# A change to a kernel

A Trainium2 kernel in raw Bass. Each change is traced through the code before it is run; then its result is given, and at the end why.

## The inputs

From the reference program:

~~~python
kernel_name = 'mk_flamingo_gated_d2_seqx_r8_7586e9'
~~~

The reference program's inputs, by name, type and shape:

~~~text
x: float32 [64, 64, 256]
ctx_512: float32 [64, 64, 64]
g_xattn: float32 [2]
g_ffn: float32 [2]
L0_ffn_gate_w: float32 [1024, 256]
L0_ffn_gate_b: float32 [1024]
L0_ffn_val_w: float32 [1024, 256]
L0_ffn_val_b: float32 [1024]
L0_ffn_out_w: float32 [256, 1024]
L0_ffn_out_b: float32 [256]
L1_xattn_Wq: float32 [2048, 256]
L1_xattn_w_kc_q: float32 [16, 128, 192]
L1_xattn_w_kc_kv: float32 [16, 128, 64]
L1_xattn_W_qr: float32 [16, 192, 64]
L1_xattn_W_kr: float32 [16, 64, 64]
L1_xattn_Wo: float32 [256, 2048]
L1_ffn_gate_w: float32 [8, 256]
L1_ffn_gate_b: float32 [8]
L1_ffn_bias: float32 [8]
L1_ffn_w1: float32 [8, 176, 256]
L1_ffn_b1: float32 [8, 176]
L1_ffn_w2: float32 [8, 256, 176]
L1_ffn_b2: float32 [8, 256]
~~~

## The kernel

This version passes the check below. Parts that the changes do not touch are left out, as marked.

~~~python
from contextlib import ExitStack
import numpy as np
import concourse.bass as bass
from concourse import mybir
ALU = mybir.AluOpType
ACT = mybir.ActivationFunctionType
AX = mybir.AxisListType
F32 = mybir.dt.float32
F16 = mybir.dt.float16
BF16 = mybir.dt.bfloat16
P = 128
BATCH, SEQ, D = 64, 64, 256
TILES = BATCH * SEQ // P
CD = 64
EPS = 1e-5
HID = 1024
HEADS1 = 16
KD, CQ, RR = 128, 192, 64
PAIRS1 = HEADS1 // 2
EXPERTS, EH = 8, 176
EB = EXPERTS * EH // P
ROUND0 = 1536.0
MAGIC = float(2 ** 23 + 0x6600)
S_Q = 2.0 ** 6
S_X = 2.0 ** 8
S_K = 2.0 ** 4
S_A = 2.0 ** 8
S_L = 2.0 ** 6
S_P = 8.0
S_R = 2.0 ** 20
S_C = 2.0 ** 6
S_B = 2.0 ** 6
S_W1 = 2.0 ** 6
S_H = 2.0 ** 6
S_W2 = 2.0 ** 6
BIG = float(1.5 * 2 ** 23)
def tiles_loop(eng, depth, stages):
    def iteration(n, parity, static):
        for lag, stage in stages:
            t = n - lag
            if static and not 0 <= t < TILES:
                continue
            stage(t, (parity - lag) % 2, (not static) or t >= 2)
    first = depth + 2 + depth % 2
    for n in range(first):
        iteration(n, n % 2, True)
    with eng.Fori(first, TILES - 1, 2) as n:
        iteration(n, 0, False)
        iteration(n + 1, 1, False)
    for n in range(TILES, TILES + depth):
        iteration(n, n % 2, True)
def build(nc, d, out, last_phase=4):
    with ExitStack() as ctx:
        def sb(name, shape, dt=F32):
            return ctx.enter_context(nc.sbuf_tensor(name, shape, dt))
        def sem(name):
            return ctx.enter_context(nc.semaphore(name))
# ... lines 58 to 91 left out
        before = sb("before", [P, 8, 8])
        b2s = sb("b2s", [EXPERTS, D])
        sel3 = sb("sel3", [24, EB, P], BF16)
        ARENA = 17 * 1024 + 256
        arena = sb("arena", [P, ARENA])
        bank = [ctx.enter_context(nc.psum_tensor(f"bank{i}", [P, 512], F32)) for i in range(8)]
        class Arena:
            def __init__(self):
                self.at = 0
# ... lines 101 to 115 left out
            def __init__(self, ph, mem, scale):
                self.scale = scale
                self.base = ph * TILES
                self.stat, self.mv, self.ve, self.rs = (
                    mem.take([2, 6]), mem.take([2, 2]), mem.take([2, 1]), mem.take([2, 1]))
                self.out = mem.take([2, D])
        passed = sem("passed")
        def held(eng, s, value):
            eng.wait_ge(s, value)
            eng.sem_inc(passed, 1)
        def stats(v, ln, t, p):
            v.bn_stats(ln.stat[:, p, :], xs[:, t, :]).then_inc(ln.bn, 1)
            held(v, ln.bn, ln.base + t + 1)
            v.bn_aggr(ln.mv[:, p, :], ln.stat[:, p, :]).then_inc(ln.agg, 1)
            v.wait_ge(ln.agg, ln.base + t + 1)
            v.tensor_scalar(ln.ve[:, p, :], ln.mv[:, p, 1:2], EPS, ln.scale ** -2, ALU.add, ALU.mult).then_inc(ln.var, 1)
        def rstd(g, ln, t, p):
            g.wait_ge(ln.var, ln.base + t + 1)
            g.tensor_tensor(ln.rs[:, p, :], ln.ve[:, p, :], half[:, :], ALU.pow).then_inc(ln.rstd, 1)
        def normalise(v, ln, t, p):
            v.wait_ge(ln.rstd, ln.base + t + 1)
            dst, src = ln.out[:, p, :], xs[:, t, :]
            if ln is ln1:
                dst = dst.rearrange("n (g k i) -> n k g i", k=8, g=4)
                src = src.rearrange("n (k g i) -> n k g i", k=8, g=4)
            v.tensor_scalar(dst, src, ln.mv[:, p, 0:1], ln.rs[:, p, :], ALU.subtract, ALU.mult).then_inc(ln.xn, 1)
# ... lines 142 to 185 left out
        N_CONST = 16 * len(const_loads)
        N_X = 16 * 3
# ... lines 188 to 222 left out
        ln3 = Norm(2, m3, S_X)
# ... lines 224 to 248 left out
        D3 = 5
# ... lines 250 to 279 left out
        def _(sp):
# ... lines 281 to 293 left out
            def pair_weights(i, p, used):
                if used:
                    sp.wait_ge(m_be, i - 1)
                    sp.wait_ge(m_ae, i - 1)
                hs2 = bass.ts(i, 2)
                sp.dma_start(wq_in[:, p], d["Wq"][hs2].rearrange("h k i -> k h i")).then_inc(m_ld[p], 16)
                sp.dma_start(cq_in[:, p], d["Cq"][hs2].rearrange("h k q -> k h q")).then_inc(m_ld[p], 16)
                for h in range(2):
                    sp.dma_start(dq_in[:, p, h], d["Dq"][bass.ts(i, 2)][h].rearrange("(c q) r -> q c r", q=96)).then_inc(m_ld[p], 16)
                sp.dma_start(et_in[:, p], d["ET"][hs2].rearrange("h r i -> r h i")).then_inc(m_ld[p], 16)
                sp.dma_start(ckv_in[:, p], d["Ckv"][hs2].rearrange("h k i -> k h i")).then_inc(m_ld[p], 16)
                sp.dma_start(wo_in[:, p], d["WoT"][hs2].rearrange("h k o -> k h o")).then_inc(m_ld[p], 16)
# ... lines 306 to 312 left out
            if last_phase >= 3:
                sp.wait_ge(f_x, TILES)
                def context(t, p, used):
                    if used:
                        sp.wait_ge(l_k2, t - 1)
                        sp.wait_ge(l_k1, t - 1)
                    for r in range(2):
                        rows = slice(64 * r, 64 * r + 64)
                        src = d["ctxT"][:, bass.ts(t, 2), :]
                        src2 = d["ctxTs"][:, bass.ts(t, 2), :]
                        sp.dma_start(kin[rows, p, 0], src).then_inc(l_kin[p], 16)
                        sp.dma_start(kin[rows, p, 1], src2).then_inc(l_kin[p], 16)
# ... lines 325 to 331 left out
            else:
                def store(t, p, used):
                    sp.wait_ge(e_x, t + 1)
                    sp.dma_start(out[bass.ts(t, P), :], xs[:, t, :]).then_inc(e_out, 16)
                tiles_loop(sp, 0, [(0, store)])
            sp.wait_ge(e_out, 16 * TILES)
        @block.gpsimd
        def _(g):
# ... lines 340 to 348 left out
            def a_keys(t, p, used):
                if used:
                    g.wait_ge(a_s, 4 * t - 4)
                src = khT[:, bass.ts(t, 2), :]
                g.tensor_tensor(kA[:, p], src.unsqueeze(2).broadcast_to([P, 2, 8, SEQ]),
                                kvmask[:, :].unsqueeze(1).unsqueeze(3).broadcast_to([P, 2, 8, SEQ]), ALU.mult).then_inc(a_kx, 1)
                src = klT[:, bass.ts(t, 2), :]
                g.tensor_tensor(kB[:, p], src.unsqueeze(2).broadcast_to([P, 2, 8, SEQ]),
                                lomask[:, :, :].unsqueeze(3).broadcast_to([P, 2, 8, SEQ]), ALU.mult).then_inc(a_kb, 1)
            def a_values(t, p, used):
                if used:
                    held(g, a_pv, t - 1)
                g.tensor_tensor(vx[:, p].rearrange("t n (k i) -> t n k i", k=2)[:, :, :, 0:8],
                                ctx2[:, bass.ts(t, 2), :].rearrange("t b (n k i) -> t (b n) k i", n=4, k=2),
                                rowhalf[:, :].unsqueeze(1).unsqueeze(3).broadcast_to([P, 8, 2, 8]),
                                ALU.mult).then_inc(a_vx, 1)
# ... lines 365 to 367 left out
            if last_phase >= 3:
                g.wait_ge(f_x, TILES)
                def twice(x, n):
                    return x.unsqueeze(2).broadcast_to([P, 2, 2, n])
                def table(x, n):
                    return x.unsqueeze(1).broadcast_to([P, 2, 2, n])
# ... lines 374 to 409 left out
        def _(a):
# ... lines 411 to 414 left out
            for j in range(6):
# ... lines 416 to 420 left out
                else:
                    m = j - 4
                    dst = wow[:, 4 * m:4 * m + 4, :]
                a.activation(dst, src if j < 4 else src.rearrange("p (c i) -> p c i", c=4), ACT.Copy).then_inc(q_ev, 1)
            def pair_evac(i, p, used):
                for h in range(2):
                    a.wait_ge(m_y, 2 * i + h + 1)
                    a.activation(ysb[:, h, :, :], bank[0][0:96, :].rearrange("q (c i) -> q c i", c=2), ACT.Copy).then_inc(m_ye, 1)
                    a.wait_ge(m_z, 2 * i + h + 1)
                    a.activation(zsb[:, h, :], bank[1][0:RR, 0:D], ACT.Copy).then_inc(m_ze, 1)
                a.wait_ge(m_a, i + 1)
                a.activation(wA[:, 0, :, bass.ts(i, P)], bank[2][:, 0:2 * P].rearrange("p (c n) -> p c n", c=2),
                             ACT.Copy, scale=S_A).then_inc(m_ah, 1)
                a.wait_ge(m_b, i + 1)
                a.activation(wB[:, 0, i, :], bank[3][:, 0:D], ACT.Copy, scale=S_B).then_inc(m_bh, 1)
# ... lines 436 to 441 left out
            def a_nmax(t, p, used):
                a.wait_ge(a_mt, t + 1)
                if used:
                    held(a, a_s, 4 * t - 4)
                a.activation(qB[64:80, p].rearrange("p b g n -> p b (g n)"),
                             bank[3][0:16, 0:2 * P].unsqueeze(1).broadcast_to([16, 2, 2 * P]),
                             ACT.Copy, scale=-1.0 / (S_Q * S_K)).then_inc(a_nm, 1)
            def a_exps(t, p, used):
                if used:
                    held(a, a_pv, t - 1)
                for j in range(4):
                    a.wait_ge(a_s, 4 * t + j + 1)
                    a.activation(PT1[:, p, j], bank[4 + j % 2][:, :], ACT.Exp, scale=8.0 ** -0.5 / (S_Q * S_K)).then_inc(a_exp, 1)
            def a_qevac(t, p, used):
                a.wait_ge(a_qt, t + 1)
                if used:
                    held(a, a_s, 4 * t - 4)
                src = bank[0][0:64, :].rearrange("p (g b n) -> p g b n", g=4, b=2)
                a.activation(qA[0:64, p].rearrange("p b g n -> p g b n"), src, ACT.Copy).then_inc(a_qe, 1)
                a.wait_ge(a_qe, 2 * t + 1)
                a.activation(qB[0:64, p], qA[0:64, p], ACT.Copy).then_inc(a_qe, 1)
            tiles_loop(a, D1, [(3, a_nmax), (3, a_exps), (1, a_qevac)])
            if last_phase >= 2:
                a.wait_ge(a_x, TILES)
                def f_xevac(t, p, used):
                    a.wait_ge(f_tr, t + 1)
                    if used:
                        held(a, f_vp, 2 * t - 2)
                    a.activation(xqT[:, p], bank[0][:, 0:P].bitcast(F16).rearrange("p (c n) -> p c n", c=2),
                                 ACT.Copy, bias=-ROUND0).then_inc(f_xe, 1)
                def f_silu(t, p, used):
                    a.wait_ge(f_g, 2 * t + 2)
                    if used:
                        held(a, f_h, t - 1)
                    a.activation(sil[:, p], gate[:, p], ACT.Silu).then_inc(f_sil, 1)
                def f_hevac(t, p, used):
                    a.wait_ge(f_ht, t + 1)
                    if used:
                        held(a, f_o, t - 1)
                    a.activation(hqT[:, p], bank[5][:, :].bitcast(F16).rearrange("p (c n) -> p c n", c=8),
                                 ACT.Copy, bias=-ROUND0).then_inc(f_he, 1)
                tiles_loop(a, D2, [(3, f_hevac), (2, f_silu), (1, f_xevac)])
            if last_phase >= 3:
                a.wait_ge(f_x, TILES)
                def l_tevac(t, p, used):
                    a.wait_ge(l_tr, t + 1)
                    if used:
                        held(a, l_qa, 2 * t - 2)
                    a.activation(xT3[:, p, 0], bank[0][:, 0:2 * P].rearrange("p (c n) -> p c n", c=2), ACT.Copy).then_inc(l_te, 1)
                def l_qevac(j):
                    def f(t, p, used):
                        if used and j == 0:
                            held(a, l_s, 2 * t - 2)
                        a.wait_ge(l_qa, 2 * t + j + 1)
                        a.activation(qa[:, p, 0, 4 * j:4 * j + 4], bank[1][:, :].rearrange("p (c n) -> p c n", c=4),
                                     ACT.Copy, scale=S_L / (S_X * S_A)).then_inc(l_qe, 1)
                    return f
                def l_nmax(t, p, used):
                    a.wait_ge(l_mt, t + 1)
                    if used:
                        held(a, l_s, 2 * t - 2)
                    a.activation(nm3[:, p], bank[3][0:16, 0:P], ACT.Copy, scale=-1.0, bias=S_P * S_L * S_K).then_inc(l_nm, 1)
                def l_exps(b):
                    def f(t, p, used):
                        a.wait_ge(l_s, 2 * t + b + 1)
                        if used:
                            held(a, l_pl, 2 * t + b - 1)
                        elif t:
                            a.wait_ge(l_pl, 2 * t + b - 1)
                        a.activation(PTf[:, b], bank[4][:, :], ACT.Exp, scale=1.0 / (S_L * S_K)).then_inc(l_exp, 1)
                        if used and b == 0:
                            held(a, l_pv, 2 * t - 2)
                        a.wait_ge(l_exp, 2 * t + b + 1)
                        a.activation(PT3[:, p, 0, b], PTf[:, b], ACT.Copy).then_inc(l_ph, 1)
                    return f
                def l_revac(b):
                    def f(t, p, used):
                        a.wait_ge(l_rb, 2 * t + b + 1)
                        if used:
                            held(a, l_c, 2 * t + b - 1)
                        elif t:
                            a.wait_ge(l_c, 2 * t + b - 1)
                        a.activation(rb3[:, b], bank[6][:, :], ACT.Copy).then_inc(l_re, 1)
                    return f
                def l_chigh(b):
                    def f(t, p, used):
                        if used and b == 0:
                            held(a, l_o, t - 1)
                        a.wait_ge(l_c, 2 * t + b + 1)
                        a.activation(cT[:, p, 0, :, 64 * b:64 * b + 64], cf[:, p, b].rearrange("p (k n) -> p k n", k=8),
                                     ACT.Copy).then_inc(l_ch, 1)
                    return f
                tiles_loop(a, D3, [(2, l_qevac(0)), (3, l_nmax), (4, l_revac(0)), (3, l_exps(0)), (4, l_revac(1)),
                                   (1, l_tevac), (4, l_chigh(0)), (2, l_qevac(1)), (3, l_exps(1)), (4, l_chigh(1))])
            if last_phase >= 4:
                a.wait_ge(l_x, TILES)
                def e_tevac(t, p, used):
                    a.wait_ge(e_tr, t + 1)
                    if used:
                        held(a, e_h, 3 * t - 3)
                    a.activation(xT4[:, p, 0], bank[0][:, 0:2 * P].rearrange("p (c n) -> p c n", c=2), ACT.Copy).then_inc(e_te, 1)
                def e_tanh(t, p, used):
                    a.wait_ge(e_rk, t + 1)
                    if used:
                        held(a, e_cc, 6 * t - 11)
                    a.activation(th4[:, p], dif4[:, p], ACT.Tanh).then_inc(e_th, 1)
                def e_ctev(t, p, used):
                    a.wait_ge(e_ct, t + 1)
                    if used:
                        held(a, e_y, t - 1)
                    a.activation(cT16[:, p], bank[2][0:24, 0:P // 2].bitcast(BF16), ACT.Copy)
                    a.activation(cTf[:, p], bank[2][0:8, P:2 * P], ACT.Copy, scale=S_H * S_W2).then_inc(e_cte, 1)
                def e_silu(c):
                    def f(t, p, used):
                        j0, j1 = CHUNKS4[c]
                        if used and c == 0:
                            held(a, e_hf, 3 * t - 3)
                        a.wait_ge(e_h, 3 * t + c + 1)
                        for j in range(j0, j1):
                            last = a.activation(sh4[:, p, j * P:(j + 1) * P], bank[3 + (p + c) % 2][:, (j - j0) * P:(j - j0 + 1) * P],
                                                ACT.Silu, bias=b1c[:, j:j + 1], scale=1.0 / (S_X * S_W1))
                        last.then_inc(e_sl, 1)
                    return f
                tiles_loop(a, D4, [(2, e_tevac), (3, e_silu(0)), (3, e_ctev), (3, e_silu(1)), (3, e_silu(2)), (2, e_tanh)])
        @block.tensor
        def _(pe):
# ... lines 568 to 571 left out
            for j in range(6):
# ... lines 573 to 575 left out
                if j < 4:
                    k, m = j // 2, j % 2
                    pe.wait_ge(q_bf, k + 1)
                    for c in range(8):
                        last = pe.transpose(dst[:, c * P:(c + 1) * P], wqb[:, c * D + m * P:c * D + (m + 1) * P], idb[:, :])
                else:
                    m = j - 4
                    pe.wait_ge(q_bf, 3)
# ... lines 584 to 588 left out
            def pair_products(i, p, used):
                pe.wait_ge(m_ld[p], 56 * i + (112 - 56 * p))
                for h in range(2):
                    if used:
                        held(pe, m_ye, 2 * i + h)
                    elif i + h:
                        pe.wait_ge(m_ye, 2 * i + h)
                    for c in range(2):
# ... lines 597 to 604 left out
                if used:
                    held(pe, m_ae, i)
                elif i:
                    pe.wait_ge(m_ae, i)
                for h in range(2):
# ... lines 610 to 613 left out
                if used:
                    held(pe, m_be, i)
                elif i:
                    pe.wait_ge(m_be, i)
                for h in range(2):
# ... lines 619 to 627 left out
            def a_trans(t, p, used):
                held(pe, ln1.xn, ln1.base + t + 1)
                if used:
                    held(pe, a_qe, 2 * t)
                    held(pe, a_ql, t)
                elif t:
                    pe.wait_ge(a_qe, 2 * t)
                    pe.wait_ge(a_ql, t)
                q = ln1.out[:, p, :].rearrange("n (g c) -> n g c", g=4)
                for g in range(4):
                    last = pe.transpose(bank[0][0:64, g * P:(g + 1) * P], q[:, g], idf[:, :])
                last.then_inc(a_qt, 1)
            def a_pass1(t, p, used):
                held(pe, a_qe, 2 * t + 1)
                held(pe, a_kx, t + 1)
                for j in range(4):
                    b, gp = j // 2, j % 2
                    if used:
                        held(pe, a_mx, 4 * t + j - 1)
                    elif 4 * t + j >= 2:
                        pe.wait_ge(a_mx, 4 * t + j - 1)
                    pe.matmul(bank[1 + j % 2][:, :], qA[0:64, p, b, 2 * gp:2 * gp + 2, :].rearrange("p g n -> p (g n)"),
                              kA[0:64, p, b].rearrange("p k n -> p (k n)"), start=True, stop=True).then_inc(a_p1, 1)
            def a_maxT(t, p, used):
                held(pe, a_mx, 4 * t + 4)
                if used:
                    held(pe, a_nm, t)
                elif t:
                    pe.wait_ge(a_nm, t)
                for gp in range(2):
                    last = pe.transpose(bank[3][0:16, gp * P:(gp + 1) * P], mx1[:, p, gp, :], idf[:, :])
                last.then_inc(a_mt, 1)
# ... lines 660 to 678 left out
            def a_sums(t, p, used):
# ... lines 680 to 692 left out
                last.then_inc(a_pv, 1)
            tiles_loop(pe, D1, [(3, a_maxT), (4, a_sums), (3, a_scores), (2, a_pass1), (1, a_trans)])
            if last_phase >= 2:
                pe.wait_ge(a_x, TILES)
                def f_trans(t, p, used):
                    held(pe, f_xm, t + 1)
                    if used:
                        held(pe, f_xe, t)
                    elif t:
                        pe.wait_ge(f_xe, t)
                    q = xm[:, p, :].bitcast(F16).rearrange("p (n two) -> p n two", two=2)[:, :, 0]
                    dst = bank[0][:, 0:P].bitcast(F16)
                    for c in range(2):
                        last = pe.transpose(dst[:, c * P:(c + 1) * P], q[:, c * P:(c + 1) * P], id16[:, :])
                    last.then_inc(f_tr, 1)
                def f_prod(t, p, used):
                    held(pe, f_xe, t + 1)
                    for j in range(4):
                        done, made = (f_g, f_gp) if j < 2 else (f_v, f_vp)
                        if used:
                            held(pe, done, 2 * t)
                        elif t:
                            pe.wait_ge(done, 2 * t)
                        for c in range(2):
                            last = pe.matmul(bank[1 + j][:, :], xqT[:, p, c, :], wgv[:, c, j * 512:(j + 1) * 512],
                                             start=(c == 0), stop=(c == 1))
                        last.then_inc(made, 1)
                def f_htrans(t, p, used):
                    held(pe, f_hm, t + 1)
                    if used:
                        held(pe, f_he, t)
                    elif t:
                        pe.wait_ge(f_he, t)
                    q = hm[:, p, :].bitcast(F16).rearrange("p (n two) -> p n two", two=2)[:, :, 0]
                    dst = bank[5][:, :].bitcast(F16)
                    for c in range(8):
                        last = pe.transpose(dst[:, c * P:(c + 1) * P], q[:, c * P:(c + 1) * P], id16[:, :])
                    last.then_inc(f_ht, 1)
                def f_outp(t, p, used):
                    held(pe, f_he, t + 1)
                    if used:
                        held(pe, f_y, t)
                    elif t:
                        pe.wait_ge(f_y, t)
                    for c in range(8):
                        last = pe.matmul(bank[6][:, 0:D], hqT[:, p, c, :], wow[:, c, :], start=(c == 0), stop=(c == 7))
                    last.then_inc(f_o, 1)
                tiles_loop(pe, D2, [(4, f_outp), (3, f_htrans), (2, f_prod), (1, f_trans)])
            if last_phase >= 3:
                pe.wait_ge(f_x, TILES)
                def l_trans(t, p, used):
                    held(pe, ln3.xn, ln3.base + t + 1)
                    if used:
                        held(pe, l_te, t)
                        held(pe, l_tl, t)
                    elif t:
                        pe.wait_ge(l_te, t)
                        pe.wait_ge(l_tl, t)
                    for c in range(2):
                        last = pe.transpose(bank[0][:, c * P:(c + 1) * P], ln3.out[:, p, c * P:(c + 1) * P], idf[:, :])
                    last.then_inc(l_tr, 1)
                def l_query(j):
                    def f(t, p, used):
                        if j == 0:
                            held(pe, l_te, t + 1)
                            held(pe, l_tl, t + 1)
                        for done in (l_qe, l_ql):
                            if used:
                                held(pe, done, 2 * t + j)
                            elif 2 * t + j:
                                pe.wait_ge(done, 2 * t + j)
                        for k in range(4):
                            pair = 4 * j + k
                            for n, (wp, xp, c) in enumerate((wp, xp, c) for wp, xp in ((0, 0), (0, 1), (1, 0)) for c in range(2)):
                                last = pe.matmul(bank[1][:, k * P:(k + 1) * P], wA[:, wp, c, pair * P:(pair + 1) * P],
                                                 xT3[:, p, xp, c, :], start=(n == 0), stop=(n == 5))
                        last.then_inc(l_qa, 1)
                    return f
                def l_pass1(j):
                    def f(t, p, used):
                        held(pe, l_qe, 2 * t + j + 1)
                        if j == 0:
                            held(pe, l_kb, 2 * t + 1)
                        if used:
                            held(pe, l_mx, 2 * t + j)
                        elif 2 * t + j:
                            pe.wait_ge(l_mx, 2 * t + j)
                        for b in range(2):
                            for k in range(4):
                                last = pe.matmul(bank[2][64 * b:64 * b + 64, k * P:(k + 1) * P],
                                                 qa[:, p, 0, 4 * j + k, 64 * b:64 * b + 64], kbd[:, p, 0, b], start=True, stop=True)
                        last.then_inc(l_p1, 1)
                    return f
                def l_maxT(t, p, used):
                    held(pe, l_mx, 2 * t + 2)
                    for done in (l_nm, l_rc):
                        if used:
                            held(pe, done, t)
                        elif t:
                            pe.wait_ge(done, t)
                    pe.transpose(bank[3][0:16, 0:P], mx3[:, p], idf[:, :]).then_inc(l_mt, 1)
                def l_scores(b):
                    def f(t, p, used):
                        if b == 0:
                            held(pe, l_nm, t + 1)
                            held(pe, l_kb, 2 * t + 2)
                            held(pe, l_ql, 2 * t + 2)
                        if used:
                            held(pe, l_exp, 2 * t + b)
                        elif 2 * t + b:
                            pe.wait_ge(l_exp, 2 * t + b)
                        dst = bank[4][:, :].rearrange("p (k n) -> p k n", k=8)
                        for n, (kp, qp) in enumerate(((0, 0), (0, 1), (1, 0))):
                            pe.matmul(dst, kbd[:, p, kp, b], qa[:, p, qp, :, 64 * b:64 * b + 64], start=(n == 0), stop=False)
                        for k in range(PAIRS1):
                            last = pe.matmul(bank[4][:, 64 * k:64 * k + 64], sel1[:, k, :], nm3[:, p, 64 * b:64 * b + 64],
                                             start=False, stop=(k == PAIRS1 - 1))
                        last.then_inc(l_s, 1)
                    return f
                def l_sums(t, p, used):
                    held(pe, l_ph, 2 * t + 2)
                    held(pe, l_pl, 2 * t + 2)
                    for b in range(2):
                        for n, (k, pp) in enumerate((k, pp) for k in range(PAIRS1) for pp in range(2)):
                            last = pe.matmul(bank[3][0:16, P + 64 * b:P + 64 * b + 64], cnt[:, k, :], PT3[:, p, pp, b, 64 * k:64 * k + 64],
                                             start=(n == 0), stop=(n == 2 * PAIRS1 - 1))
                    last.then_inc(l_sum, 1)
                def l_recips(b):
                    def f(t, p, used):
                        if b == 0:
                            held(pe, l_rh, t + 1)
                            held(pe, l_rl, t + 1)
                        if used:
                            held(pe, l_re, 2 * t + b)
                        elif 2 * t + b:
                            pe.wait_ge(l_re, 2 * t + b)
                        for k in range(PAIRS1):
                            last = pe.matmul(bank[6][:, 64 * k:64 * k + 64], selr[:, k, :], rr3[:, p, 64 * b:64 * b + 64],
                                             start=True, stop=True)
                        last.then_inc(l_rb, 1)
                    return f
                def l_weighted(b):
                    def f(t, p, used):
                        if b == 0:
                            held(pe, l_vb, 2 * t + 2)
                        if used:
                            held(pe, l_c, 2 * t + b)
                        elif 2 * t + b:
                            pe.wait_ge(l_c, 2 * t + b)
                        for n, (vp, pp) in enumerate(((0, 0), (0, 1), (1, 0))):
                            last = pe.matmul(bank[5][:, :], vbd[:, p, vp, b], PT3[:, p, pp, b], start=(n == 0), stop=(n == 2))
                        last.then_inc(l_pv, 1)
                    return f
                def l_outp(part):
                    def f(t, p, used):
                        if part == 0:
                            held(pe, l_ch, 2 * t + 2)
                            held(pe, l_cl, 2 * t + 2)
                            if used:
                                held(pe, l_x, t)
                            elif t:
                                pe.wait_ge(l_x, t)
                        for k in range(4 * part, 4 * part + 4):
                            for n, (cp, wp) in enumerate(((0, 0), (0, 1), (1, 0))):
                                last = pe.matmul(bank[7][:, 0:D], cT[:, p, cp, k, :], wB[:, wp, k, :],
                                                 start=(k == 0 and n == 0), stop=(k == PAIRS1 - 1 and n == 2))
                        if part == 1:
                            last.then_inc(l_o, 1)
                    return f
                tiles_loop(pe, D3, [(2, l_query(0)), (4, l_sums), (3, l_maxT), (5, l_outp(0)), (5, l_outp(1)),
                                    (4, l_recips(0)), (3, l_scores(0)), (2, l_pass1(0)), (4, l_weighted(0)),
                                    (4, l_recips(1)), (1, l_trans), (2, l_query(1)), (4, l_weighted(1)),
                                    (3, l_scores(1)), (2, l_pass1(1))])
            if last_phase >= 4:
                pe.wait_ge(l_x, TILES)
                def e_trans(t, p, used):
                    held(pe, ln4.xn, ln4.base + t + 1)
                    for done in (e_te, e_tl):
                        if used:
                            held(pe, done, t)
                        elif t:
                            pe.wait_ge(done, t)
                    for c in range(2):
                        last = pe.transpose(bank[0][:, c * P:(c + 1) * P], ln4.out[:, p, c * P:(c + 1) * P], idf[:, :])
                    last.then_inc(e_tr, 1)
                def e_score(t, p, used):
                    held(pe, e_te, t + 1)
                    held(pe, e_tl, t + 1)
                    if used:
                        held(pe, e_s1, t)
                    elif t:
                        pe.wait_ge(e_s1, t)
                    for n, (xp, wp, c) in enumerate((xp, wp, c) for xp, wp in ((0, 0), (0, 1), (1, 0)) for c in range(2)):
                        last = pe.matmul(bank[1][:, 0:8], xT4[:, p, xp, c, :], gw16[:, wp, c, :], start=(n == 0), stop=(n == 5))
                    last.then_inc(e_sc, 1)
                def e_combT(t, p, used):
                    held(pe, e_cc, 6 * t + 6)
                    if used:
                        held(pe, e_cte, t)
                    elif t:
                        pe.wait_ge(e_cte, t)
                    pe.transpose(bank[2][0:24, 0:P // 2].bitcast(BF16), cpart[:, p], idb[:, :])
                    pe.transpose(bank[2][0:8, P:2 * P], comb[:, p], idf[:, :]).then_inc(e_ct, 1)
                def e_hid(c):
                    def f(t, p, used):
                        j0, j1 = CHUNKS4[c]
                        if used:
                            held(pe, e_sl, 3 * t + c - 1)
                        elif 3 * t + c >= 2:
                            pe.wait_ge(e_sl, 3 * t + c - 1)
                        for j in range(j0, j1):
                            for n, (wp, xp, k) in enumerate((wp, xp, k) for wp, xp in ((0, 0), (0, 1), (1, 0)) for k in range(2)):
                                last = pe.matmul(bank[3 + (p + c) % 2][:, (j - j0) * P:(j - j0 + 1) * P], w1T[:, wp, k, j * P:(j + 1) * P],
                                                 xT4[:, p, xp, k, :], start=(n == 0), stop=(n == 5))
                        last.then_inc(e_h, 1)
                    return f
                def e_spread(c):
                    def f(t, p, used):
                        j0, j1 = CHUNKS4[c]
                        if c == 0:
                            held(pe, e_cte, t + 1)
                        if used:
                            held(pe, e_hf, 3 * t + c - 1)
                        elif 3 * t + c >= 2:
                            pe.wait_ge(e_hf, 3 * t + c - 1)
                        for j in range(j0, j1):
                            last = pe.matmul(bank[5 + (p + c) % 2][:, (j - j0) * P:(j - j0 + 1) * P], sel3[:, j, :], cT16[:, p],
                                             start=True, stop=True)
                        last.then_inc(e_cb2, 1)
                    return f
                def e_outp(t, p, used):
                    held(pe, e_hs, t + 1)
                    if used:
                        held(pe, e_x, t)
                    elif t:
                        pe.wait_ge(e_x, t)
                    for n, (j, hp, wp) in enumerate((j, hp, wp) for j in range(EB) for hp, wp in ((0, 0), (0, 1), (1, 0))):
                        pe.matmul(bank[7][:, 0:D], hs[:, p, hp, j * P:(j + 1) * P], w2T[:, wp, j, :], start=(n == 0), stop=False)
                    pe.matmul(bank[7][:, 0:D], cTf[:, p], b2s[:, :], start=False, stop=True).then_inc(e_y, 1)
                tiles_loop(pe, D4, [(2, e_trans), (3, e_hid(0)), (3, e_hid(1)), (3, e_combT), (3, e_spread(0)), (3, e_spread(1)), (2, e_score),
                                    (3, e_hid(2)), (3, e_spread(2)), (4, e_outp)])
        @block.vector
        def _(v):
# ... lines 936 to 967 left out
            def pair_evac(i, p, used):
                v.wait_ge(m_ah, i + 1)
                v.scalar_tensor_tensor(wA[:, 1, :, bass.ts(i, P)], bank[2][:, 0:2 * P].rearrange("p (c n) -> p c n", c=2),
                                       S_A, wA[:, 0, :, bass.ts(i, P)], ALU.mult, ALU.subtract).then_inc(m_ae, 1)
                v.wait_ge(m_bh, i + 1)
                v.scalar_tensor_tensor(wB[:, 1, i, :], bank[3][:, 0:D], S_B, wB[:, 0, i, :], ALU.mult, ALU.subtract).then_inc(m_be, 1)
# ... lines 974 to 984 left out
            v.wait_ge(w_lo, 2)
            def norm_of(ln, guard):
                def f(t, p, used):
                    if used:
                        guard(t)
                    normalise(v, ln, t, p)
                return f
            def a_max(t, p, used):
                if used:
                    held(v, a_mt, t - 1)
                for j in range(4):
                    b, gp = j // 2, j % 2
                    v.wait_ge(a_p1, 4 * t + j + 1)
                    v.tensor_reduce(mx1[:, p, gp, 8 * b:8 * b + 8], bank[1 + j % 2][:, :].rearrange("p (k n) -> p k n", k=8),
                                    AX.X, ALU.max).then_inc(a_mx, 1)
            def a_qlow(t, p, used):
                v.wait_ge(a_qe, 2 * t + 1)
                if used:
                    held(v, a_s, 4 * t - 4)
                v.tensor_tensor(qA[64:128, p].rearrange("p b g n -> p g b n"),
                                bank[0][0:64, :].rearrange("p (g b n) -> p g b n", g=4, b=2),
                                qA[0:64, p].rearrange("p b g n -> p g b n"), ALU.subtract).then_inc(a_ql, 1)
            def a_final(t, p, used):
                o = bank[6][:, 0:288].rearrange("p (h i) -> p h i", h=32)
                v.wait_ge(a_pv, t + 1)
                v.reciprocal(rec1[:, p], o[:, :, 8:9]).then_inc(a_rec, 1)
                v.wait_ge(a_rec, t + 1)
                v.tensor_tensor(att1[:, p], o[:, :, 0:8], rec1[:, p].broadcast_to([P, 32, 8]), ALU.mult).then_inc(a_att, 1)
                v.wait_ge(a_att, t + 1)
                v.scalar_tensor_tensor(xs[:, t, :], att1[:, p].rearrange("p h i -> p (h i)"), gT[:, 0:1], xs[:, t, :],
                                       ALU.mult, ALU.add).then_inc(a_x, 1)
            tiles_loop(v, D1, [(4, a_final), (0, lambda t, p, u: stats(v, ln1, t, p)),
                               (1, norm_of(ln1, lambda t: held(v, a_qt, t - 1))), (2, a_max), (1, a_qlow)])
            if last_phase >= 2:
                v.wait_ge(a_x, TILES)
                v.wait_ge(q_ev, 6)
                def f_quant(t, p, used):
                    v.wait_ge(ln2.xn, ln2.base + t + 1)
                    v.tensor_reduce(gx[:, p, 0:1], ln2.out[:, p, :], AX.X, ALU.max, apply_absolute_value=True).then_inc(f_ab, 1)
                    v.wait_ge(f_ab, t + 1)
                    v.tensor_scalar(gx[:, p, 1:2], gx[:, p, 0:1], 1e-5, 1.0 / 127.0, ALU.max, ALU.mult).then_inc(f_c1, 1)
                    v.wait_ge(f_c1, t + 1)
                    v.reciprocal(gx[:, p, 2:3], gx[:, p, 1:2]).then_inc(f_c2, 1)
                    v.tensor_scalar(sg[:, p, :], gam[:, 0:2], gx[:, p, 1:2], None, ALU.mult).then_inc(f_sc, 1)
                    v.wait_ge(f_c2, t + 1)
                    if used:
                        held(v, f_tr, t - 1)
                    v.tensor_scalar(xm[:, p, :], ln2.out[:, p, :], gx[:, p, 2:3], MAGIC, ALU.mult, ALU.add).then_inc(f_xm, 1)
                def f_gv(t, p, used):
                    if used:
                        held(v, f_sil, t - 1)
                    v.wait_ge(f_sc, t + 1)
                    for k, (made, done, dst) in enumerate(((f_gp, f_g, gate), (f_vp, f_v, val))):
                        for j in range(2):
                            v.wait_ge(made, 2 * t + j + 1)
                            v.scalar_tensor_tensor(dst[:, p, j * 512:(j + 1) * 512], bank[1 + 2 * k + j][:, :], sg[:, p, k:k + 1],
                                                   bgv[:, k, j * 512:(j + 1) * 512], ALU.mult, ALU.add).then_inc(done, 1)
                def f_hidden(t, p, used):
                    v.wait_ge(f_sil, t + 1)
# ... lines 1044 to 1056 left out
                def f_final(t, p, used):
                    v.wait_ge(f_o, t + 1)
                    v.scalar_tensor_tensor(yb[:, p], bank[6][:, 0:D], gh[:, p, 3:4], bo[:, :], ALU.mult, ALU.add).then_inc(f_y, 1)
                    v.wait_ge(f_y, t + 1)
                    v.scalar_tensor_tensor(xs[:, t, :], yb[:, p], gT[:, 2:3], xs[:, t, :], ALU.mult, ALU.add).then_inc(f_x, 1)
                tiles_loop(v, D2, [(4, f_final), (2, f_gv), (0, lambda t, p, u: stats(v, ln2, t, p)),
                                   (1, norm_of(ln2, lambda t: None)), (1, f_quant), (2, f_hidden)])
            if last_phase >= 3:
                v.wait_ge(f_x, TILES)
                v.wait_ge(g_done, 4)
                for p in range(2):
                    v.memset(rr3[:, p], 0.0).then_inc(l_z, 1)
                v.wait_ge(l_z, 2)
                def l_max(j):
                    def f(t, p, used):
                        if used and j == 0:
                            held(v, l_mt, t - 1)
                        v.wait_ge(l_p1, 2 * t + j + 1)
                        v.tensor_reduce(mx3[:, p, 8 * j:8 * j + 8], bank[2][:, :].rearrange("p (k n) -> p k n", k=8),
                                        AX.X, ALU.max).then_inc(l_mx, 1)
                    return f
                def l_tlow(t, p, used):
                    v.wait_ge(l_te, t + 1)
                    v.tensor_tensor(xT3[:, p, 1], bank[0][:, 0:2 * P].rearrange("p (c n) -> p c n", c=2), xT3[:, p, 0],
                                    ALU.subtract).then_inc(l_tl, 1)
                def l_qlow(j):
                    def f(t, p, used):
                        v.wait_ge(l_qe, 2 * t + j + 1)
                        v.scalar_tensor_tensor(qa[:, p, 1, 4 * j:4 * j + 4].rearrange("p k n -> p (k n)"), bank[1][:, :],
                                               S_L / (S_X * S_A), qa[:, p, 0, 4 * j:4 * j + 4].rearrange("p k n -> p (k n)"),
                                               ALU.mult, ALU.subtract).then_inc(l_ql, 1)
                    return f
                def l_plow(b):
                    def f(t, p, used):
                        v.wait_ge(l_ph, 2 * t + b + 1)
                        v.tensor_tensor(PT3[:, p, 1, b], PTf[:, b], PT3[:, p, 0, b], ALU.subtract).then_inc(l_pl, 1)
                    return f
                def l_rsum(t, p, used):
                    v.wait_ge(l_sum, t + 1)
                    v.reciprocal(rs3[:, p], bank[3][0:16, P:2 * P]).then_inc(l_rc, 1)
                    v.wait_ge(l_rc, t + 1)
                    if used:
                        held(v, l_rb, 2 * t - 2)
                    v.tensor_scalar(rr3[0:16, p], rs3[:, p], S_R, None, ALU.mult).then_inc(l_rh, 1)
                    v.wait_ge(l_rh, t + 1)
                    v.scalar_tensor_tensor(rr3[32:48, p], rs3[:, p], S_R, rr3[0:16, p], ALU.mult, ALU.subtract).then_inc(l_rl, 1)
                def l_context(b):
                    def f(t, p, used):
                        v.wait_ge(l_re, 2 * t + b + 1)
                        v.wait_ge(l_pv, 2 * t + b + 1)
                        v.scalar_tensor_tensor(cf[:, p, b], bank[5][:, :], S_C / (S_R * S_K), rb3[:, b],
                                               ALU.mult, ALU.mult).then_inc(l_c, 1)
                    return f
                def l_clow(b):
                    def f(t, p, used):
                        v.wait_ge(l_ch, 2 * t + b + 1)
                        half_b = slice(64 * b, 64 * b + 64)
                        v.tensor_tensor(cT[:, p, 1, :, half_b], cf[:, p, b].rearrange("p (k n) -> p k n", k=8),
                                        cT[:, p, 0, :, half_b], ALU.subtract).then_inc(l_cl, 1)
                    return f
                def l_final(t, p, used):
                    v.wait_ge(l_o, t + 1)
                    v.scalar_tensor_tensor(xs[:, t, :], bank[7][:, 0:D], g3s[:, 0:1], xs[:, t, :], ALU.mult, ALU.add).then_inc(l_x, 1)
                tiles_loop(v, D3, [(2, l_qlow(0)), (0, lambda t, p, u: stats(v, ln3, t, p)),
                                   (1, norm_of(ln3, lambda t: held(v, l_tr, t - 1))), (4, l_rsum), (5, l_final),
                                   (3, l_plow(0)), (2, l_max(0)), (4, l_context(0)), (1, l_tlow), (4, l_clow(0)),
                                   (2, l_qlow(1)), (4, l_context(1)), (2, l_max(1)), (3, l_plow(1)), (4, l_clow(1))])
            if last_phase >= 4:
                v.wait_ge(l_x, TILES)
                def e_route(t, p, used):
                    v.wait_ge(e_sc, t + 1)
                    v.scalar_tensor_tensor(sc4[:, p], bank[1][:, 0:8], 1.0 / (S_X * S_W1), gb8[:, 0, :], ALU.mult, ALU.add).then_inc(e_s1, 1)
                    v.wait_ge(e_s1, t + 1)
                    sj = sc4[:, p].unsqueeze(1).broadcast_to([P, 8, 8])
                    se = sc4[:, p].unsqueeze(2).broadcast_to([P, 8, 8])
                    v.tensor_tensor(gt[:, p], sj, se, ALU.is_gt).then_inc(e_rt, 1)
                    v.tensor_tensor(eq[:, p], sj, se, ALU.is_equal).then_inc(e_rt, 1)
                    v.wait_ge(e_rt, 7 * t + 2)
                    v.tensor_tensor(eq[:, p], eq[:, p], before[:, :, :], ALU.mult).then_inc(e_rt, 1)
                    v.wait_ge(e_rt, 7 * t + 3)
                    v.tensor_tensor(gt[:, p], gt[:, p], eq[:, p], ALU.add).then_inc(e_rt, 1)
                    v.wait_ge(e_rt, 7 * t + 4)
                    v.tensor_reduce(rank[:, p], gt[:, p], AX.X, ALU.add).then_inc(e_rt, 1)
                    v.wait_ge(e_rt, 7 * t + 5)
                    v.tensor_scalar(half4[:, p], rank[:, p], 1.5, 0.5, ALU.is_lt, ALU.mult).then_inc(e_rt, 1)
                    v.wait_ge(e_rt, 7 * t + 6)
                    v.tensor_tensor(es4[:, p], half4[:, p], sc4[:, p], ALU.mult).then_inc(e_rt, 1)
                    v.wait_ge(e_rt, 7 * t + 7)
                    v.tensor_reduce(mid4[:, p], es4[:, p], AX.X, ALU.add).then_inc(e_md, 1)
                    v.wait_ge(e_md, t + 1)
# ... lines 1147 to 1164 left out
                def e_tlow(t, p, used):
                    v.wait_ge(e_te, t + 1)
                    v.tensor_tensor(xT4[:, p, 1], bank[0][:, 0:2 * P].rearrange("p (c n) -> p c n", c=2), xT4[:, p, 0],
                                    ALU.subtract).then_inc(e_tl, 1)
                def e_scale(c):
                    def f(t, p, used):
                        j0, j1 = CHUNKS4[c]
                        v.wait_ge(e_sl, 3 * t + c + 1)
                        v.wait_ge(e_cb2, 3 * t + c + 1)
                        v.scalar_tensor_tensor(hf[:, p, j0 * P:j1 * P], sh4[:, p, j0 * P:j1 * P], S_H, bank[5 + (p + c) % 2][:, 0:(j1 - j0) * P],
                                               ALU.mult, ALU.mult).then_inc(e_hf, 1)
                    return f
                def e_split(t, p, used):
                    v.wait_ge(e_hf, 3 * t + 3)
                    if used:
                        held(v, e_y, t - 1)
                    v.tensor_copy(hs[:, p, 0], hf[:, p]).then_inc(e_hh, 1)
                    v.wait_ge(e_hh, t + 1)
                    v.tensor_tensor(hs[:, p, 1], hf[:, p], hs[:, p, 0], ALU.subtract).then_inc(e_hs, 1)
                def e_final(t, p, used):
                    v.wait_ge(e_y, t + 1)
                    v.scalar_tensor_tensor(xs[:, t, :], bank[7][:, 0:D], g3s[:, 1:2], xs[:, t, :], ALU.mult, ALU.add).then_inc(e_x, 1)
                tiles_loop(v, D4, [(5, e_final), (3, e_comb), (0, lambda t, p, u: stats(v, ln4, t, p)),
                                   (1, norm_of(ln4, lambda t: held(v, e_tr, t - 1))), (2, e_tlow), (3, e_scale(0)), (3, e_scale(1)),
                                   (2, e_route), (3, e_scale(2)), (3, e_split)])
def constants():
# ... lines 1191 to 1207 left out
    c["sel3"] = np.tile((unit[None, :] == np.arange(8)[:, None]).astype(np.float32).reshape(8, EB, P), (3, 1, 1))
# ... lines 1209 to 1220 left out
    def diagonal(a):
        return (S_K * np.kron(np.eye(2, dtype=f), a)).reshape(P, 2, 64).astype(f)
# ... lines 1223 to 1226 left out
def kernel(x, ctx_512, g_xattn, g_ffn, L0_ffn_gate_w, L0_ffn_gate_b, L0_ffn_val_w, L0_ffn_val_b, L0_ffn_out_w,
# ... lines 1228 to 1253 left out
    d = {k[3:]: nc.dram_tensor(k, v.shape, mybir.dt.from_np(v.dtype), kind="ExternalInput").ap()
         for k, v in arrays.items()}
    out = nc.dram_tensor("out", (BATCH * SEQ, D), F32, kind="ExternalOutput").ap()
# ... lines 1257 to 1259 left out
LAST_PHASE = 4
~~~

## The check

Each version is built for the chip and then run in the instruction-level simulator with its race detector on. The run must end, and the outputs must be finite and agree with the reference within bounds. A version can fail by a data race, a semaphore race, a deadlock, NaN or inf, wrong values, a read of memory that it has not written, or a refusal by the build. The simulator fills memory that was never written with NaN and refuses most reads of bytes that still belong to an earlier tile. The race detector takes semaphore waits and drains, with what follows from them, as order. Queue order serves between TensorE's matmuls and transposes, except in the row-tile case below; on another engine it does not order a compute instruction's write after an earlier compute instruction's read, whatever the distance. It also counts as data races, when nothing orders them, two engines on one PSUM bank and 32-partition quadrant, reads included; two matmuls from different row tiles of one tiling mode into one bank and quadrant; and two Pool instructions in which different Q7 cores both read or both write the same 16 partitions, the cores being counted from each operand's start partition. A wait on an engine's compute instruction covers its earlier compute instructions. Most reads of SBUF or PSUM bytes last written under another tensor's name are refused, padding included.

## Change 1, to the kernel above

~~~diff
--- before.py
+++ after.py
@@ -531,7 +531,7 @@
                         a.activation(cT[:, p, 0, :, 64 * b:64 * b + 64], cf[:, p, b].rearrange("p (k n) -> p k n", k=8),
                                      ACT.Copy).then_inc(l_ch, 1)
                     return f
-                tiles_loop(a, D3, [(2, l_qevac(0)), (3, l_nmax), (4, l_revac(0)), (3, l_exps(0)), (4, l_revac(1)),
+                tiles_loop(a, D3, [(2, l_qevac(0)), (3, l_nmax), (3, l_exps(0)), (4, l_revac(0)), (4, l_revac(1)),
                                    (1, l_tevac), (4, l_chigh(0)), (2, l_qevac(1)), (3, l_exps(1)), (4, l_chigh(1))])
             if last_phase >= 4:
                 a.wait_ge(l_x, TILES)
@@ -785,11 +785,11 @@
                     return f
                 def l_maxT(t, p, used):
                     held(pe, l_mx, 2 * t + 2)
-                    for done in (l_nm, l_rc):
-                        if used:
-                            held(pe, done, t)
-                        elif t:
-                            pe.wait_ge(done, t)
+                    if used:
+                        held(pe, l_nm, t)
+                        held(pe, l_rc, t - 1)
+                    elif t:
+                        pe.wait_ge(l_nm, t)
                     pe.transpose(bank[3][0:16, 0:P], mx3[:, p], idf[:, :]).then_inc(l_mt, 1)
                 def l_scores(b):
                     def f(t, p, used):
@@ -812,6 +812,10 @@
                 def l_sums(t, p, used):
                     held(pe, l_ph, 2 * t + 2)
                     held(pe, l_pl, 2 * t + 2)
+                    if used and not isinstance(t, int):
+                        held(pe, l_nm, t + 2)
+                    else:
+                        pe.wait_ge(l_nm, min(t + 2, TILES))
                     for b in range(2):
                         for n, (k, pp) in enumerate((k, pp) for k in range(PAIRS1) for pp in range(2)):
                             last = pe.matmul(bank[3][0:16, P + 64 * b:P + 64 * b + 64], cnt[:, k, :], PT3[:, p, pp, b, 64 * k:64 * k + 64],
@@ -859,9 +863,9 @@
                         if part == 1:
                             last.then_inc(l_o, 1)
                     return f
-                tiles_loop(pe, D3, [(2, l_query(0)), (4, l_sums), (3, l_maxT), (5, l_outp(0)), (5, l_outp(1)),
-                                    (4, l_recips(0)), (3, l_scores(0)), (2, l_pass1(0)), (4, l_weighted(0)),
-                                    (4, l_recips(1)), (1, l_trans), (2, l_query(1)), (4, l_weighted(1)),
+                tiles_loop(pe, D3, [(2, l_query(0)), (3, l_maxT), (4, l_sums), (5, l_outp(0)), (3, l_scores(0)), (2, l_pass1(0)),
+                                    (5, l_outp(1)), (4, l_recips(0)), (4, l_weighted(0)), (4, l_recips(1)),
+                                    (1, l_trans), (2, l_query(1)), (4, l_weighted(1)),
                                     (3, l_scores(1)), (2, l_pass1(1))])
             if last_phase >= 4:
                 pe.wait_ge(l_x, TILES)
@@ -1117,9 +1121,9 @@
                 def l_final(t, p, used):
                     v.wait_ge(l_o, t + 1)
                     v.scalar_tensor_tensor(xs[:, t, :], bank[7][:, 0:D], g3s[:, 0:1], xs[:, t, :], ALU.mult, ALU.add).then_inc(l_x, 1)
-                tiles_loop(v, D3, [(2, l_qlow(0)), (0, lambda t, p, u: stats(v, ln3, t, p)),
-                                   (1, norm_of(ln3, lambda t: held(v, l_tr, t - 1))), (4, l_rsum), (5, l_final),
-                                   (3, l_plow(0)), (2, l_max(0)), (4, l_context(0)), (1, l_tlow), (4, l_clow(0)),
+                tiles_loop(v, D3, [(2, l_qlow(0)), (4, l_rsum), (0, lambda t, p, u: stats(v, ln3, t, p)),
+                                   (1, norm_of(ln3, lambda t: held(v, l_tr, t - 1))), (2, l_max(0)), (3, l_plow(0)),
+                                   (5, l_final), (4, l_context(0)), (1, l_tlow), (4, l_clow(0)),
                                    (2, l_qlow(1)), (4, l_context(1)), (2, l_max(1)), (3, l_plow(1)), (4, l_clow(1))])
             if last_phase >= 4:
                 v.wait_ge(l_x, TILES)
~~~

### Trace

1. The diff, hunk by hunk.
   - ACT list, phase 3: `l_exps(0)` moves ahead of `l_revac(0)`. Touches banks 4 and 6, `PTf`, `PT3`, `rb3`.
   - `l_maxT`: the wait on `l_rc` drops from `t` to `t - 1`, and is absent for t = 1. Touches bank 3, columns 0:128.
   - `l_sums`: a new wait `l_nm >= t + 2`, capped at TILES on static trips. Touches bank 3, columns 128:256.
   - PE list: `l_maxT` now precedes `l_sums`; `l_scores(0)` and `l_pass1(0)` move between `l_outp(0)` and `l_outp(1)`, ahead of `l_recips(0)`. Touches banks 2, 3, 4, 6, 7.
   - DVE list: `l_rsum` moves ahead of `stats`; `l_max(0)` and `l_plow(0)` move ahead of `l_final`. Touches `rs3`, `rr3`, `mx3`, `PT3`, `xs`.

2. Loop bounds. With D3 = 5, `first` = 5 + 2 + 1 = 8. Static trips are n = 0..7, the Fori covers n = 8..31, and static trips n = 32..36 end it. For lag 4 the runtime t is 4..27, so t + 2 is at most 29. Static t = 28..31 takes the `else` branch, since t is an int there: 30, 31, 32, then min(33, 32) = 32. TILES = 32 increments of `l_nm` exist, so the last value is reachable. Only `l_nmax` increments `l_nm`, on ACT in order, so no second producer can meet this wait. The mixed form `held`/`wait_ge` changes no threshold.

3. Bank 3 on a middle trip, n = 10. PE runs `maxT(7)`, then `sums(6)`. The accessors of partitions 0-15 are PE, ACT (`nmax`) and DVE (`reciprocal` in `l_rsum`). Every pair must be ordered whatever the columns, since the Trainium skill's PSUM page makes the collision unit bank × quadrant, reads included.
   - `maxT(7)` waits `l_nm >= 7`, so `nmax(6)` is done, and `l_rc >= 6`, so the reciprocal of tile 5 is done. Could the reciprocal of tile 6 be running? It waits `l_sum >= 7`, set by `sums(6)`, which PE issues after `maxT(7)`. No.
   - `sums(6)` waits `l_nm >= 8`, so `nmax(7)` has finished reading. The reciprocal of tile 5 was already covered through `maxT(7)`.
   - Reciprocal of tile 6 against `nmax(7)`: reached only after `sums(6)`, itself after `nmax(7)`. Against `nmax(8)`: that needs `l_mt >= 9`, and `maxT(8)` waits `l_rc >= 7`, which is this reciprocal.
   The new pair of waits replaces the old one exactly.

4. Bank 3 at the ends. At n = 3, `maxT(0)` has no earlier reader. At n = 4, `maxT(1)` waits `l_nm >= 1` and no reciprocal has existed; `sums(0)` waits `l_nm >= 2`, and `nmax(1)` is fed by `maxT(1)` just issued. At n = 5, `maxT(2)` waits `l_rc >= 1`.
   At n = 35 there is no `maxT(32)`. `sums(31)` runs with PE having waited only `l_rc >= 30` at `maxT(31)`. Is the reciprocal of tile 30, the 31st, unordered against `sums(31)`? At n = 34 PE ran `recips(0)` for tile 30 with `held(pe, l_rh, t + 1)`, value 31. The `tensor_scalar` that makes 31 follows `v.wait_ge(l_rc, t + 1)`, also 31. So that read ended before `sums(31)` was issued.

5. Accumulation bits. The maxT transpose starts its own group and `sums` starts each of its two with `start=(n == 0)`. A start clears the bits of the bank in quadrant 0, but the previous group there is complete each time, as PE never interleaves `maxT` with `sums`. Bank 7's group is now open across `scores(0)` and `pass1(0)`; those write banks 4 and 2, and the zero region is the output's own bank. No partial sum is lost.

6. Does `sums` wait on work that itself waits for `sums`? At trip n it needs `nmax(n-3)`. ACT reaches that after `qevac0(n-2)`, which needs `query0(n-2)`, first in PE's trip, needing `l_te` and `l_tl` from trip n-1. `nmax(n-3)` needs `maxT(n-3)`, just before `sums`, which needs `max1(n-3)` and `rsum(n-5)`, both from DVE's trip n-1. `sums` also needs `plow1(n-4)`, again trip n-1. No loop.

7. The rest of the trip, followed across the three queues.
   - DVE: `qlow0` needs `qevac0`; `rsum(n-4)` needs `sums`, with rr3 guarded by `l_rb >= 2t - 2`, old. `stats(n)`, `norm(n-1)` next. Could delaying `stats(n)` starve Pool, and Pool starve PE before `sums`? `sums(n-4)` needs only trip n-1 work, plus `query0`, `qevac0`, `maxT` and `nmax`, which use no Pool result of trip n. The Pool loop is left out; on the printed lines, trip n-1 rests on `stats(n-1)`, already issued.
   - PE: `outp0(n-5)` needs `chigh1`, `clow1` of n-5 and `final(n-6)`, all trip n-1. `scores0(n-3)` needs `nmax(n-3)`, `qlow1(n-3)` and `exps1(n-4)`. `pass1_0(n-2)` needs `qevac0` and `max1(n-3)`.
   - DVE `max0(n-2)` then meets `pass1_0`; `plow0(n-3)` meets `exps0(n-3)`, which ACT now issues directly after `nmax`, before any wait on `recips`. `final(n-5)` meets `outp1`, issued before `recips0`.
   - `recips0` has `l_rh` and `l_rl` from the early `rsum`. `recips1` needs `revac0(n-4)`, whose guard is `context0(n-5)`. `context0` needs `revac0` and `weighted0`.
   - `trans(n-1)` needs the early norm; `tevac` follows `revac1`; `tlow`, then `chigh0`, `clow0`, `qevac1`, `qlow1`, `weighted1`, `context1`, `scores1`, `exps1`, `pass1_1`, `max1`, `plow1` close as an increasing chain.

8. Reuse of buffers on DVE, where the check does not let queue order protect an earlier read.
   - `rs3[:, p]` rewritten at tile t while the `l_rl` instruction of t-2 reads it? `rsum(t)` follows `l_sum`, from PE after `recips0(t-2)`, which held `l_rl >= t - 1`. Ordered.
   - `ln3.mv[:, p]` rewritten by `stats(t)` after `normalise(t-2)` read it? At DVE trip t-1, `tlow(t-2)` waited on `l_te`, whose chain passes `trans(t-2)` and `ln3.xn`. That still precedes `stats(t)`.
   - `mx3` by the earlier `max0(t)`: guard `l_mt >= t - 1` is in the function itself.
   - `cf[:, p, b]`: `context0(t)` follows `weighted0(t)`, after PE's `outp0(t-2)` held `l_cl >= 2t - 2`.

9. Reuse on ACT. `PTf[:, b]` is guarded by `l_pl >= 2t + b - 1`; for t = 5, b = 0 that is 9, `plow0(4)`. `PT3` is guarded by `l_pv >= 2t - 2`, and the PE order `sums(t-2)` before `weighted1(t-2)` still makes that cover the sums' reads. `rb3` is guarded by `l_c`. All travel with the moved functions. Bank 4 rewriting by `scores1` waits `l_exp >= 2t + 1`, and bank 6 by `recips1` waits `l_re >= 2t + 1`.

10. Weighing. No new operand, shape or allocation appears, so build rules and uninitialised bytes are untouched; arithmetic is the same. The riskiest access is the reciprocal's read of bank 3 against `maxT` and `nmax` with the relaxed `l_rc`. It is closed by `held(pe, l_nm, t + 2)` before `sums` and, at the tail, by `held(pe, l_rh, t + 1)` in `l_recips`. The residual doubt is the Pool loop that is left out. The forecast is that the version passes.

Verdict before the run: it passes the check (chance of passing: 88 in 100).

### Result

The version passed the check.

## Why change 1 passed

A near version deadlocked:

~~~text
DeadlockException: Deadlock detected!
simulate(): machine quiescent with 16 timeline(s) still parked — deadlock:
  core 0 I-1215: parked on SemWait { wait: SyncWait { sync_type: semaphore, id: 197, ant_name: Some("l_mt"), wait_mode: sem_ge_imm, wait_value: Some(2), wait_reg: None }, receive_overhead_ns: 8 }
  core 0 I-211: parked on SemWait { wait: SyncWait { sync_type: semaphore, id: 188, ant_name: Some("l_k2"), wait_mode: sem_ge_reg, wait_value: None, wait_reg: Some("SP_SP_tiles_loop_fori_191_i_snap_194") }, receive_overhead_ns: 0 }
[cut]
~~~

From that version to this one:

~~~diff
--- before.py
+++ after.py
@@ -786,9 +786,9 @@
                 def l_maxT(t, p, used):
                     held(pe, l_mx, 2 * t + 2)
-                    for done in (l_nm, l_rc):
-                        if used:
-                            held(pe, done, t)
-                        elif t:
-                            pe.wait_ge(done, t)
+                    if used:
+                        held(pe, l_nm, t)
+                        held(pe, l_rc, t - 1)
+                    elif t:
+                        pe.wait_ge(l_nm, t)
                     pe.transpose(bank[3][0:16, 0:P], mx3[:, p], idf[:, :]).then_inc(l_mt, 1)
                 def l_scores(b):
~~~

The riskiest point is `(3, l_maxT), (4, l_sums)`: PE now issues `maxT` of tile n-3 before `sums` of tile n-4. The reciprocal of tile n-4 waits `l_sum`, so it follows that `sums`. `maxT` may therefore ask only for the reciprocal of tile n-5, and `held(pe, l_rc, t - 1)` asks for exactly that.

The near version kept `l_rc >= t`. At n = 4, `maxT(1)` then needs `l_rc >= 1`, the reciprocal of tile 0. That needs `l_sum >= 1` from `sums(0)`, which PE issues after `maxT(1)`: a cycle. The message shows a wait `l_mt >= 2`. This is likely ACT's `nmax(1)`, since `a.wait_ge(l_mt, t + 1)` gives 2 there. The PE wait itself is not in the printed part.

The looser wait opens no race in bank 3. `sums` waits `l_nm >= t + 2`, which covers `nmax` of the next tile. The next `maxT` waits for this tile's reciprocal. The PSUM page's rule makes bank × quadrant the unit, reads included. In the passing kernel, `l_sums` stood before `l_maxT`, so `l_rc >= t` could be met.

On a chip. No chip run of this version is shown, and a pass in the simulator leaves that open.

The trace in hindsight. Steps 3, 4 and 6 decided it. Step 6 has `maxT(n-3)` needing `rsum(n-5)` from DVE's previous trip, so no loop forms, and step 4 finds no reciprocal wait at n = 4, where the near version stuck. Step 3 shows that the two waits together still order bank 3. Recounted, the tail also holds: `sums(31)` at n = 35 is covered by `l_rh >= 31` from n = 34. Step 7 rested on the left-out Pool loop and said so; the pass settles that doubt for the simulator.

To carry over. When two stages of different lag swap places on one in-order queue, recompute each cross-engine wait of the stage now issued first: it must not need a result that depends on the other stage's current trip, and the bank they share needs a replacement order.
